# A change to a kernel

A Trainium2 kernel in raw Bass. Each change is traced through the code before it is run; then its result is given, and at the end why.

## The inputs

The reference program's inputs, by name, type and shape:

~~~text
x: float32 [128, 32, 128]
ctx_1024: float32 [128, 257, 128]
mask_1x1xSxS2_ik0: int32 [1, 1, 32, 257]
L0_xattn_Wq: float32 [128, 128]
L0_xattn_bq: float32 [128]
L0_xattn_Wk: float32 [128, 128]
L0_xattn_bk: float32 [128]
L0_xattn_Wv: float32 [128, 128]
L0_xattn_bv: float32 [128]
L0_xattn_Wo: float32 [128, 128]
L0_xattn_bo: float32 [128]
L0_attn_u_w: float32 [128, 384]
L0_attn_u_b: float32 [384]
L0_attn_v_w: float32 [128, 384]
L0_attn_v_b: float32 [384]
L0_attn_o_w: float32 [384, 128]
L0_attn_o_b: float32 [128]
L0_attn_pos_w: float32 [1, 64]
L0_attn_pos_b: float32 [64]
L0_attn_lw0: float32 [64, 64]
L0_attn_lb0: float32 [64]
L0_attn_lw1: float32 [64, 64]
L0_attn_lb1: float32 [64]
L0_attn_lw2: float32 [64, 64]
L0_attn_lb2: float32 [64]
L0_attn_out_w: float32 [64, 384]
L0_attn_out_b: float32 [384]
L0_ffn_gate_weight: float32 [8, 128]
L0_ffn_w_gate: float32 [8, 64, 128]
L0_ffn_w_up: float32 [8, 64, 128]
L0_ffn_w_down: float32 [8, 128, 64]
L0_ffn_ws_gate: float32 [128, 128]
L0_ffn_ws_up: float32 [128, 128]
L0_ffn_ws_down: float32 [128, 128]
L1_xattn_Wq: float32 [128, 128]
L1_xattn_bq: float32 [128]
L1_xattn_Wk: float32 [128, 128]
L1_xattn_bk: float32 [128]
L1_attn_W_in: float32 [512, 128]
L1_attn_conv_w: float32 [256, 1, 4]
L1_attn_conv_b: float32 [256]
L1_attn_W_x: float32 [33, 256]
L1_attn_W_dt: float32 [256, 1]
L1_attn_b_dt: float32 [256]
L1_attn_A_log: float32 [16]
L1_attn_D_param: float32 [256]
L1_attn_W_out: float32 [128, 256]
L1_attn_ln_g: float32 [256]
L1_attn_ln_b: float32 [256]
L1_ffn_P_w: float32 [64, 128]
L1_ffn_U1: float32 [12, 64]
L1_ffn_U2: float32 [12, 64]
L1_ffn_U3: float32 [12, 64]
L1_ffn_W1: float32 [12, 128, 128]
L1_ffn_W2: float32 [12, 128, 128]
L1_ffn_b2: float32 [12, 128]
~~~

## The kernel

This version passes the check below. Parts that the changes do not touch are left out, as marked.

~~~python
import numpy as np
from contextlib import ExitStack
import concourse.bass as bass
import concourse.mybir as mybir
F32 = mybir.dt.float32
BF16 = mybir.dt.bfloat16
I32 = mybir.dt.int32
ALU = mybir.AluOpType
ACT = mybir.ActivationFunctionType
AX = mybir.AxisListType
P = 128
NB, S, D = 128, 32, 128
S2 = 257
BT = P // S
T = NB // BT
BANK = 512
EPS = 1e-5
XH, XD = 16, 8
CH = 4
UN = 2 * BT
MASKED = -3.0e38
# ... lines 22 to 24 left out
    def sem(name):
        g.sems.append(nc.alloc_semaphore(f"{prefix}_{name}"))
        return g.sems[-1]
# ... lines 28 to 32 left out
def tensor_makers(nc, ctx, prefix):
    def sb(name, shape, dt=F32):
        return ctx.enter_context(nc.sbuf_tensor(f"{prefix}_{name}", shape, dt))
    def ps(name, shape, dt=F32):
        return ctx.enter_context(nc.psum_tensor(f"{prefix}_{name}", shape, dt))
    return sb, ps
# ... lines 39 to 47 left out
def norm_coefficients(nc, g, act, dve, step, w, width=D):
# ... lines 49 to 54 left out
    nc.vector.tensor_tensor(w[:, 1, :], v0, v1, ALU.add).then_inc(step, 1)
    nc.vector.tensor_tensor(w[:, 2, :], m0, m1, ALU.add).then_inc(step, 1)
    dve.wait_ge(step, 3)
    nc.vector.scalar_tensor_tensor(w[:, 3, :], w[:, 0, :], 0.25, w[:, 0, :], ALU.mult, ALU.mult).then_inc(step, 1)
    nc.vector.tensor_scalar(w[:, 1, :], w[:, 1, :], 1.0 / width, EPS, ALU.mult, ALU.add).then_inc(step, 1)
    dve.wait_ge(step, 5)
    nc.vector.tensor_tensor(w[:, 0, :], w[:, 1, :], w[:, 3, :], ALU.add).then_inc(step, 1)
# ... lines 62 to 72 left out
def stage_cross0(nc, g):
    scale = 1.0 / float(np.sqrt(XD))
    with ExitStack() as ctx:
        sem = sem_maker(nc, g, "x0")
        sb, ps = tensor_makers(nc, ctx, "x0")
        w_qkv = sb("w_qkv", [P, 3, D])
        w_o = sb("w_o", [P, D])
        w_om = sb("w_om", [P, CH, D])
        cols = sb("cols", [P, 3])
        bo_b = sb("bo_b", [P, D])
        bv_b = sb("bv_b", [P, P])
        out_bias = sb("out_bias", [P, D])
        one_col = sb("one_col", [P, 1])
# ... lines 86 to 94 stand in the diff
        qT = sb("qT", [P, P])
        qblk = [sb(f"qblk{p}", [P, BT * P]) for p in range(2)]
        kT = [sb(f"kT{p}", [P, BT * S2]) for p in range(2)]
        v = [sb(f"v{p}", [P, BT * 2 * D]) for p in range(2)]
        v_tail = [sb(f"v_tail{p}", [P, D]) for p in range(2)]
        neg_max = [sb(f"neg_max{p}", [P, BT * CH]) for p in range(2)]
        sums = [sb(f"sums{p}", [P, BT * CH]) for p in range(2)]
        probs = [sb(f"probs{p}", [P, BT * CH, S2]) for p in range(2)]
        rsum = sb("rsum", [P, BT * CH])
        pT = [sb(f"pT{p}", [P, BANK]) for p in range(4)]
        p_tail = sb("p_tail", [P, BT, P])
        o_raw = sb("o_raw", [P, BANK])
        o_norm = sb("o_norm", [P, CH, BT, S])
# ... lines 108 to 114 stand in the diff
        w_in, mask_in = sem("w_in"), sem("mask_in")
        ctx_in = [sem(f"ctx_in{p}") for p in range(2)]
        one_ready = sem("one_ready")
        prep_dve, prep_pe, ln_step = sem("prep_dve"), sem("prep_pe"), sem("ln_step")
        xn_ready, xnT_psum, xnT_sb = sem("xn_ready"), sem("xnT_psum"), sem("xnT_sb")
        qT_psum, q_sb, qblk_sb = sem("qT_psum"), sem("q_sb"), sem("qblk_sb")
        k_psum, k_sb = sem("k_psum"), sem("k_sb")
        tails_psum, tails_sb = sem("tails_psum"), sem("tails_sb")
        v_psum, v_sb = sem("v_psum"), sem("v_sb")
        scores_psum, max_sb, exp_sb = sem("scores_psum"), sem("max_sb"), sem("exp_sb")
        pT_psum, pT_sb, av_done = sem("pT_psum"), sem("pT_sb"), sem("av_done")
        ptail_psum, ptail_sb = sem("ptail_psum"), sem("ptail_sb")
        rsum_sb, r_psum = sem("rsum_sb"), sem("r_psum")
        ctx_last_sb, rsum_b_sb = sem("ctx_last_sb"), sem("rsum_b_sb")
        o_done, o_sb, on_sb = sem("o_done"), sem("o_sb"), sem("on_sb")
# ... lines 130 to 136 stand in the diff
            for q in range(XQ):
                src = g.dram["x"][q * QT * BT:(q + 1) * QT * BT].rearrange("(t b) s d -> (b s) t d", b=BT)
                sp.dma_start(g.x[:, q * QT:(q + 1) * QT, :], src).then_inc(x_in[q], 16)
            def load(t, p):
                sp.dma_start(ctx_t[p][:, :].rearrange("d (b k) -> d b k", b=BT),
# ... lines 142 to 149 left out
        def _(pool):
            def one(a, b):
                return one_col[:, :].unsqueeze(2).to_broadcast([P, a, b])
            def last_rows(t, p):
                pool.wait_ge(ctx_in[p], (t - p) * 8 + 16)
                if not (isinstance(t, int) and t == 0):
                    pool.wait_ge(tails_psum, t)
                rows = ctx_t[p][:, :].rearrange("d (b k) -> d b k", b=BT)[:, :, S2 - 1:S2]
                nc.gpsimd.tensor_tensor(ctx_last[:, :, :], rows.to_broadcast([P, BT, CH]), one(BT, CH), ALU.mult).then_inc(ctx_last_sb, 1)
            def add_bias(t):
                pool.wait_ge(xn_ready, t + 1)
                nc.gpsimd.tensor_tensor(g.x[:, t, :], g.x[:, t, :], out_bias[:, :], ALU.add).then_inc(biased, 1)
# ... lines 162 to 168 stand in the diff
                                        ALU.mult).then_inc(qblk_sb, 1)
            def spread_sums(t):
                pool.wait_ge(rsum_sb, t + 1)
                nc.gpsimd.tensor_tensor(rsum_b[:, :, :], rsum[:, :].unsqueeze(2).to_broadcast([P, BT * CH, S]),
                                        one(BT * CH, S), ALU.mult)\
# ... lines 174 to 192 left out
        def _(pe):
            mm, tr = nc.tensor.matmul, nc.tensor.transpose
            def fill_xnT(t):
                pe.wait_ge(xn_ready, t + 1)
                tr(m_ps[:, 0:P], xn[:, :], g.ident[:, :]).then_inc(xnT_psum, 1)
            def fill_qT(t):
                pe.wait_ge(xnT_sb, t + 1)
                mm(m_ps[:, P:2 * P], w_qkv[:, 0, :], xnT[:, :], start=True, stop=True).then_inc(qT_psum, 1)
            def fill_k(t, p, n):
                if n == 0:
                    pe.wait_ge(tails_sb, t * 2 + 2)
                else:
                    pe.wait_ge(k_sb, t * 2 + n)
                mm(m_ps[:, :], w_qkv[:, 1, :], ctx_t[p][:, n * BANK:(n + 1) * BANK], start=True, stop=True).then_inc(k_psum, 1)
            def fill_tails(t, p):
                pe.wait_ge(ctx_in[p], (t - p) * 8 + 16)
                mm(m_ps[:, 2 * P:2 * P + BT], w_qkv[:, 1, :], ctx_t[p][:, 2 * BANK:BT * S2], start=True, stop=True)
                pe.wait_ge(ctx_last_sb, t + 1)
                mm(m_ps[0:BT * CH, 3 * P:4 * P], ctx_last[:, :, :], w_qkv[:, 2, :], start=True, stop=True).then_inc(tails_psum, 1)
            def fill_v(t, p, n):
                pe.wait_ge(k_sb, t * 2 + 2)
                if n == 1:
                    pe.wait_ge(v_sb, t * 2 + 1)
                for j in range(4):
                    b, k = 2 * n + j // 2, j % 2
# ... lines 218 to 235 stand in the diff
                if not (isinstance(t, int) and t == 0 and u < 2):
                    pe.wait_ge(pT_sb, t * UN + u - 1)
                for j in range(2):
                    for k in range(2):
                        n = 2 * j + k
                        ins = tr(pT_ps[u % 2][:, n * P:(n + 1) * P], probs[p][:, 2 * u + j, k * P:(k + 1) * P],
                                 g.ident[:, :])
                ins.then_inc(pT_psum, 1)
            def attend(t, p, b):
                pe.wait_ge(pT_sb, t * UN + 2 * b + 2)
                if b == 0:
                    pe.wait_ge(v_sb, t * 2 + 2)
                if b == 0 and not (isinstance(t, int) and t == 0):
                    pe.wait_ge(o_sb, t)
                for k in range(2):
                    for c in range(CH):
                        q = slice(S * c, S * c + S)
                        n = 2 * (c % 2) + k
                        ins = mm(o_ps[q, b * P:(b + 1) * P], v[p][:, (2 * b + k) * D + S * c:(2 * b + k) * D + S * c + S],
                                 pT[(2 * b + c // 2) % 4][:, n * P:(n + 1) * P], start=(b == 0 and k == 0), stop=False,
                                 skip_group_check=True)
                ins.then_inc(av_done, 1)
            def attend_tail(t, p):
                pe.wait_ge(ptail_sb, t + 1)
                mm(o_ps[:, :], v_tail[p][:, :], p_tail[:, :, :], start=False, stop=True,
                   skip_group_check=True).then_inc(o_done, 1)
            def fill_ptail(p):
                tr(m_ps[0:BT * CH, P:2 * P], probs[p][:, :, S2 - 1], g.ident[:, :]).then_inc(ptail_psum, 1)
            def fill_r(t):
                pe.wait_ge(rsum_b_sb, t + 1)
                for b in range(BT):
                    ins = tr(m_ps[:, b * P:(b + 1) * P], rsum_b[:, b * CH:(b + 1) * CH, :], g.ident[:, :])
                ins.then_inc(r_psum, 1)
            def fill_out(t):
                pe.wait_ge(on_sb, t + 1)
                for h in range(CH):
                    ins = mm(m_ps[:, 0:D], o_norm[:, h, :, :], w_om[:, h, :], start=(h == 0), stop=(h == CH - 1))
# ... lines 273 to 316 stand in the diff
            fill_xnT(0)
            fill_qT(0)
            fill_tails(0, 0)
            pe.wait_ge(q_sb, 1)
# ... lines 321 to 332 stand in the diff
            fill_ptail(1)
            pe.wait_ge(ptail_sb, T)
            fill_r(T - 1)
            attend_tail(T - 1, 1)
            fill_out(T - 1)
        @block.scalar
        def _(act):
            def copy_k(t, p, n):
                act.wait_ge(k_psum, t * 2 + n + 1)
                nc.scalar.activation(kT[p][:, n * BANK:(n + 1) * BANK], m_ps[:, :], ACT.Identity,
                                     bias=cols[:, 1:2]).then_inc(k_sb, 1)
            def copy_v(t, p, n):
# ... lines 345 to 368 stand in the diff
            for n, name in enumerate(("bq", "bk", "bv")):
                nc.scalar.dma_start(cols[:, n:n + 1], g.dram[f"L0_xattn_{name}"].rearrange("(p a) -> p a", a=1)).then_inc(w_in, 16)
# ... lines 371 to 386 stand in the diff
                tile(i * 2 + 2, 0, True, True)
            tile(T - 1, 1, True, False)
            copy_o(T - 1)
        @block.vector
        def _(dve):
            vec = nc.vector
# ... lines 393 to 406 stand in the diff
                vec.tensor_tensor(v_tail[p][0:BT * CH, :].rearrange("r (c e) -> r c e", c=CH),
# ... lines 408 to 417 stand in the diff
                    dve.wait_ge(av_done, t * BT + u // 2 - 1)
                vec.tensor_copy(pT[u % 4][:, :], pT_ps[u % 2][:, :]).then_inc(pT_sb, 1)
            def copy_ptail(t):
                dve.wait_ge(ptail_psum, t + 1)
                vec.tensor_tensor(p_tail[0:BT * CH, :, :], m_ps[0:BT * CH, P:2 * P].unsqueeze(1).to_broadcast([BT * CH, BT, P]),
                                  tailmask[:, 0, :].unsqueeze(2).to_broadcast([BT * CH, BT, P]),
                                  ALU.mult).then_inc(ptail_sb, 1)
            def recip(t, p):
                dve.wait_ge(exp_sb, t * UN + UN)
                vec.reciprocal(rsum[:, :], sums[p][:, :]).then_inc(rsum_sb, 1)
            def normalise(t):
# ... lines 429 to 431 left out
                vec.tensor_tensor(o_norm[:, :, :, :], o_raw[:, :].rearrange(four, b=BT, h=CH),
                                  m_ps[:, :].rearrange(four, b=BT, h=CH), ALU.mult).then_inc(on_sb, 1)
            def add_out(t):
                dve.wait_ge(out_psum, t + 1)
                dve.wait_ge(biased, t + 1)
                vec.tensor_tensor(g.x[:, t, :], g.x[:, t, :], m_ps[:, 0:D], ALU.add).then_inc(x_sb, 1)
            def moments(t):
# ... lines 439 to 472 stand in the diff
            dve.wait_ge(w_in, 16 * W_LOADS)
            vec.tensor_copy(bv_b[:, :], cols[:, 2:3].to_broadcast([P, P])).then_inc(prep_dve, 1)
            vec.tensor_tensor(w_om[:, :, :], w_o[:, :].unsqueeze(1).to_broadcast([P, CH, D]),
                              headmask[:, :].unsqueeze(2).to_broadcast([P, CH, D]), ALU.mult).then_inc(prep_dve, 1)
            vec.memset(p_tail[:, :, :], 0.0).then_inc(prep_dve, 1)
            for p in range(2):
                vec.memset(v_tail[p][:, :], 0.0).then_inc(prep_dve, 1)
            vec.tensor_scalar(headmask_s[:, :], headmask[:, :], scale, None, ALU.mult).then_inc(prep_dve, 1)
            dve.wait_ge(mask_in, 16 * CH)
# ... lines 482 to 496 stand in the diff
            normalise(T - 1)
            add_out(T - 1)
            moments(T - 1)
            dve.wait_ge(stats_sb, T)
def split_row(vec, dve, done, base, src, masks, work, out):
# ... lines 502 to 512 left out
    run(vec.scalar_tensor_tensor(f, hi, masks[:, 1:2], f, ALU.mult, ALU.add))
    run(vec.tensor_copy(hi, rest))
    run(vec.scalar_tensor_tensor(f, hi, masks[:, 2:3], f, ALU.mult, ALU.add))
# ... lines 516 to 523 left out
def stage_mixer0(nc, g):
    with ExitStack() as ctx:
        sem = sem_maker(nc, g, "m0")
        sb, ps = tensor_makers(nc, ctx, "m0")
# ... lines 528 to 546 left out
        mult = sb("mult", [FR, E1])
        lnw = sb("lnw", [P, 4, T])
        xn, xnT = sb("xn", [P, D]), [sb(f"xnT{p}", [P, P]) for p in range(2)]
# ... lines 550 to 553 left out
        gT_out_ps = ps("gT_out_ps", [P, BANK])
        u_ps, v_ps = ps("u_ps", [P, BANK]), ps("v_ps", [P, BANK])
        f_ps = ps("f_ps", [P, BT, BANK])
        y_xT_ps = ps("y_xT_ps", [P, BANK])
        w_in, line, ln_step, ready, bias_step = sem("w_in"), sem("line"), sem("ln_step"), sem("ready"), sem("bias_step")
        xn_ready, xnT_psum, xnT_sb = sem("xn_ready"), sem("xnT_psum"), sem("xnT_sb")
# ... lines 560 to 568 left out
        def _(sp):
# ... lines 570 to 578 left out
            for b in range(BT):
                q = slice(b * S, b * S + S)
# ... lines 581 to 596 left out
        def before(t, n):
            return not isinstance(t, int) or t + n < T
        def after(t, n):
            return not isinstance(t, int) or t - n >= 0
# ... lines 601 to 609 left out
        def _(pe):
# ... lines 611 to 613 left out
            for n in range(5):
# ... lines 615 to 618 left out
                bias = [pos_w[:, 1, :], lb[:, 0, :], lb[:, 1, :], lb[:, 2, :], out_b[:, :]][n]
                mm(u_ps[0:S, 0:width], pos[:, :] if n == 0 else hT[:, :], rhs, start=True, stop=False)
                mm(u_ps[0:S, 0:width], ones1[:, 0:S], bias, start=False, stop=True).then_inc(line, 1)
# ... lines 622 to 627 left out
            def turn_xn(t):
                pe.wait_ge(xn_ready, t + 1)
                wait(pe, gated_sb, t - 2)
                wait(pe, xnT_sb, t)
                tr(y_xT_ps[:, E1:E1 + P], xn[:, :], g.ident[:, :]).then_inc(xnT_psum, 1)
            def to_v(t, p):
                pe.wait_ge(xnT_sb, t + 1)
                wait(pe, v_sb, t)
                mm(v_ps[:, 0:E1], xnT[p][:, :], w_uv[:, 1, :], start=True, stop=False)
                mm(v_ps[:, 0:E1], ones[:, :], uvb[:, E1:2 * E1], start=False, stop=True).then_inc(v_psum, 1)
            def to_u(t, p):
                wait(pe, u_sb, t)
                mm(u_ps[:, 0:E1], xnT[p][:, :], w_uv[:, 0, :], start=True, stop=False)
                mm(u_ps[:, 0:E1], ones[:, :], uvb[:, 0:E1], start=False, stop=True).then_inc(u_psum, 1)
            def transform(t):
                pe.wait_ge(v_sb, t + 1)
                for b in range(BT):
                    q = slice(b * S, b * S + S)
                    ins = mm(f_ps[0:FR, b, 0:E1], dft[q, :, :].rearrange("n m k -> n (m k)"), v[q, :], start=True, stop=True)
                ins.then_inc(sums_psum, 1)
            def back(t, nxt):
                pe.wait_ge(prod_sb, t * 2 + 2)
                if nxt:
                    pe.wait_ge(xnT_sb, t + 3)
# ... lines 652 to 687 left out
        def _(act):
            norm_coefficients(nc, g, act, None, ln_step, lnw)
            for n in range(4):
# ... lines 691 to 693 left out
                nc.scalar.activation(rr[:, n, 0:1], ss[:, n:n + 1], ACT.Sqrt, scale=1.0 / R0).then_inc(line, 1)
# ... lines 695 to 700 left out
            def copy_xnT(t, p):
                act.wait_ge(xnT_psum, t + 1)
                nc.scalar.activation(xnT[p][:, :], y_xT_ps[:, E1:E1 + P], ACT.Copy).then_inc(xnT_sb, 1)
            def copy_gT(t):
                act.wait_ge(gT_psum, t + 1)
                nc.scalar.activation(gT[:, :], gT_out_ps[:, 0:E1], ACT.Copy).then_inc(gT_sb, 1)
            def tile(t, p):
                if before(t, 1):
                    silu_v(t + 1)
                if before(t, 2):
                    copy_xnT(t + 2, p)
# ... lines 712 to 715 left out
            copy_xnT(0, 0)
            silu_v(0)
            silu_u(0, 0)
            copy_xnT(1, 1)
# ... lines 720 to 722 left out
        def _(pool):
            pool.wait_ge(w_in, 16 * N_LOADS)
            with pool.Fori(0, T // 2) as i:
                for p in range(2):
                    t = i * 2 + p
                    pool.wait_ge(xn_ready, t + 1)
                    nc.gpsimd.tensor_tensor(g.x[:, t, :], g.x[:, t, :], ob[:, :], ALU.add).then_inc(biased, 1)
        @block.vector
        def _(dve):
# ... lines 732 to 736 left out
            for n in range(4):
                k = n * ROUND
                dve.wait_ge(line, k + 3)
                vec.tensor_scalar(rr[:, n, 1:2], rr[:, n, 0:1], SRMS_EPS, None, ALU.add).then_inc(line, 1)
# ... lines 741 to 753 left out
            def norm(t):
                vec.tensor_scalar(xn[:, :], g.x[:, t, :], g.rstd[:, bass.ds(t, 1)], g.shift[:, bass.ds(t, 1)],
                                  ALU.mult, ALU.add).then_inc(xn_ready, 1)
# ... lines 757 to 766 left out
            def add_out(t):
                dve.wait_ge(out_psum, t + 1)
                dve.wait_ge(biased, t + 1)
                vec.tensor_tensor(g.x[:, t, :], g.x[:, t, :], gT_out_ps[:, E1:E1 + D], ALU.add).then_inc(x_sb, 1)
                dve.wait_ge(x_sb, t + 1)
                vec.bn_stats(g.bn[:, t, :], g.x[:, t, :]).then_inc(stats_sb, 1)
            def tile(t, p):
                products(t)
                if before(t, 3):
                    dve.wait_ge(xnT_psum, t + 3)
                    norm(t + 3)
# ... lines 778 to 781 left out
            norm(0)
            for t in (1, 2):
                dve.wait_ge(xnT_psum, t)
                norm(t)
# ... lines 786 to 788 left out
GT = 4
NG = T // GT
TOK = GT * P
NE, EI = 8, 64
# ... lines 793 to 797 left out
def wait(eng, sem, value):
    if not (isinstance(value, int) and value <= 0):
        eng.wait_ge(sem, value)
def top_lists(vec, run, alone, scores, rows, width, r):
    alone()
    for j in rows:
        run(vec.max(r["sorted"][:, j, :], scores[:, j, 0:width]), last=(j == rows[-1]))
def mark_top(vec, run, alone, scores, rows, r):
    alone()
    for j in rows:
        run(vec.match_replace(r["marked"][:, j, :], r["taken"][:, j, :], scores[:, j, :], TAKEN), last=(j == rows[-1]))
def take_top(vec, run, alone, scores, width, top, r):
    rows = range(scores.shape[1])
    top_lists(vec, run, alone, scores, rows, width, r)
    run(vec.tensor_copy(r["taken"][:, :, 0:top], r["sorted"][:, :, 0:top]))
    mark_top(vec, run, alone, scores, rows, r)
    run(vec.tensor_tensor(r["sel"], scores[:, :, 0:width], r["marked"][:, :, 0:width], ALU.not_equal))
def split_three(vec, run, value, parts, hi, rest):
    run(vec.tensor_copy(hi, value))
    run(vec.tensor_copy(parts[0], hi), last=False)
    run(vec.tensor_tensor(rest, value, hi, ALU.subtract))
    run(vec.tensor_copy(hi, rest))
    run(vec.tensor_copy(parts[1], hi), last=False)
    run(vec.tensor_tensor(parts[2], rest, hi, ALU.subtract))
def stage_experts0(nc, g):
    with ExitStack() as ctx:
        sem = sem_maker(nc, g, "e0")
        sb, ps = tensor_makers(nc, ctx, "e0")
# ... lines 826 to 830 left out
        xnT = [sb(f"xnT{p}", [P, TOK]) for p in range(2)]
        scores = sb("scores", [P, GT, NE + 8 - TOP0])
# ... lines 833 to 840 left out
        m_ps = ps("m_ps", [P, BANK])
        g_ps = [ps(f"g_ps{p}", [P, BANK]) for p in range(2)]
# ... lines 843 to 845 left out
        w_in, ln_step, pads = sem("w_in"), sem("ln_step"), sem("pads")
# ... lines 847 to 944 left out
        def _(dve):
            vec = nc.vector
            def norm(n):
                for k in range(GT):
                    t = n * GT + k
                    vec.tensor_scalar(xn[:, k, :], g.x[:, t, :], g.rstd[:, bass.ds(t, 1)], g.shift[:, bass.ds(t, 1)],
                                      ALU.mult, ALU.add).then_inc(xn_ready, 1)
            def copy_xT(n, p):
                dve.wait_ge(xT_psum, n + 1)
                vec.tensor_copy(xnT[p][:, :], m_ps[:, :]).then_inc(xT_sb, 1)
# ... lines 955 to 962 left out
            def routing_top(n):
                run, done = runner(n, 0)
                dve.wait_ge(scores_sb, n + 1)
                take_top(vec, run, lambda: dve.sem_inc(waited, 1), scores[:, :, :], NE, TOP0, r)
# ... lines 967 to 978 left out
            def copy_weights(n, p):
                dve.wait_ge(wT_psum, n + 1)
                vec.tensor_copy(weightT[p][0:3 * NE, :], m_ps[0:3 * NE, :]).then_inc(wT_sb, 1)
# ... lines 982 to 992 left out
            def add_out(n):
                dve.wait_ge(down, n * HC + HC)
                xs = g.x[:, bass.ds(n * GT, GT), :]
                vec.tensor_tensor(xs, xs, o_ps[:, :].rearrange("p (k d) -> p k d", k=GT), ALU.add).then_inc(x_sb, 1)
# ... lines 997 to 1015 left out
            vec.memset(scores[:, :, NE:], PAD).then_inc(pads, 1)
# ... lines 1017 to 1050 left out
def stage_cross1(nc, g):
    inv = 1.0 / 32.0
    with ExitStack() as ctx:
        sem = sem_maker(nc, g, "x1")
        sb, ps = tensor_makers(nc, ctx, "x1")
        w_q, w_k = sb("w_q", [P, D]), sb("w_k", [P, D])
        cols = sb("cols", [P, 2])
# ... lines 1058 to 1063 left out
        xnT, qT, qkT = ([sb(f"{n}{p}", [P, P]) for p in range(2)] for n in ("xnT", "qT", "qkT"))
        c = [sb(f"c{p}", [P, 1]) for p in range(2)]
        neg, bias = sb("neg", [P, 2, 2]), sb("bias", [P, 2])
        sums, rsum = sb("sums", [P, 2]), sb("rsum", [P, 2])
        probs = [sb(f"probs{p}", [P, S2]) for p in range(2)]
# ... lines 1069 to 1071 left out
        s_ps = [ps(f"s_ps{p}", [P, BANK]) for p in range(2)]
        w_in, ln_step = sem("w_in"), sem("ln_step")
        ctxT_in, ctx_in, last_in = ([sem(f"{n}{p}") for p in range(2)] for n in ("ctxT_in", "ctx_in", "last_in"))
        xn_ready, xT_psum, xT_sb, q_psum, q_sb = (sem(n) for n in ("xn_ready", "xT_psum", "xT_sb", "q_psum", "q_sb"))
        qk_psum, qk_sb, scores_psum, max_sb = (sem(n) for n in ("qk_psum", "qk_sb", "scores_psum", "max_sb"))
# ... lines 1077 to 1079 left out
        W_LOADS = 4
        @block.sync
        def _(sp):
# ... lines 1083 to 1086 left out
            def load_l(t, p):
                src = g.dram["ctx"][bass.ds(t * BT, BT)]
                sp.dma_start(ctx_l[p % 2][:, :, :], src[:, 2 * P:S2, :].rearrange("b k d -> k b d")).then_inc(last_in[p % 2], 16)
            sp.dma_start(w_q[:, :], g.dram["L1_xattn_Wq_T"]).then_inc(w_in, 16)
            sp.dma_start(w_k[:, :], g.dram["L1_xattn_Wk"]).then_inc(w_in, 16)
            sp.dma_start(cols[:, 0:1], g.dram["L1_xattn_bq"].rearrange("(p a) -> p a", a=1)).then_inc(w_in, 16)
            sp.dma_start(cols[:, 1:2], g.dram["L1_xattn_bk"].rearrange("(p a) -> p a", a=1)).then_inc(w_in, 16)
# ... lines 1094 to 1096 left out
            def step(t, p):
# ... lines 1098 to 1103 left out
                if p % 2 and inside(t) and inside(t + 4):
                    sp.wait_ge(scores_psum, t + 1)
# ... lines 1106 to 1113 left out
        def _(pe):
            mm, tr = nc.tensor.matmul, nc.tensor.transpose
            def step(t, n):
# ... lines 1117 to 1121 left out
                if inside(t + 2):
                    pe.wait_ge(xT_sb, t + 3)
                    wait(pe, q_sb, t + 2)
                    mm(q_ps[:, 0:P], w_q[:, :], xnT[p][:, :], start=True, stop=True).then_inc(q_psum, 1)
                if inside(t + 1):
                    pe.wait_ge(q_sb, t + 2)
                    wait(pe, qk_sb, (t + 1) * 2)
                    mm(k_ps[:, 0:P], w_k[:, :], qT[o][:, :], start=True, stop=True)
                    mm(k_ps[:, P:P + 1], qT[o][:, :], cols[:, 1:2], start=True, stop=True).then_inc(qk_psum, 1)
                if inside(t):
# ... lines 1132 to 1139 left out
                    ins.then_inc(scores_psum, 1)
                if inside(t - 1):
# ... lines 1142 to 1145 left out
                    tr(p_ps[0:1, 2 * P:3 * P], probs[o][:, 2 * P:S2], g.ident[:, :]).then_inc(pT_psum, 1)
# ... lines 1147 to 1163 left out
            pe.wait_ge(w_in, 16 * W_LOADS)
# ... lines 1165 to 1168 left out
        def _(act):
            def step(t, p):
                o = 1 - p
                if inside(t + 2):
                    act.wait_ge(q_psum, t + 3)
                    nc.scalar.activation(qT[p][:, :], q_ps[:, 0:P], ACT.Identity, bias=cols[:, 0:1]).then_inc(q_sb, 1)
                if inside(t + 3):
                    act.wait_ge(xT_psum, t + 4)
                    nc.scalar.activation(xnT[o][:, :], x_ps[:, 0:P], ACT.Copy).then_inc(xT_sb, 1)
# ... lines 1178 to 1182 left out
            act.wait_ge(w_in, 16 * W_LOADS)
# ... lines 1184 to 1186 left out
        def _(dve):
            vec = nc.vector
            def norm(t, p):
                vec.tensor_scalar(xn[p][:, :], g.x[:, t, :], g.rstd[:, bass.ds(t, 1)], g.shift[:, bass.ds(t, 1)],
                                  ALU.mult, ALU.add).then_inc(xn_ready, 1)
            def step(t, p):
# ... lines 1193 to 1201 left out
                if inside(t):
                    dve.wait_ge(scores_psum, t + 1)
                    vec.tensor_reduce(neg[:, p, 0:1], s_ps[p][:, 0:S2], AX.X, ALU.max, negate=True).then_inc(max_sb, 1)
                    dve.wait_ge(max_sb, t + 1)
# ... lines 1206 to 1215 left out
                if inside(t - 2):
                    dve.wait_ge(o_psum, t - 1)
                    dve.wait_ge(rsum_sb, t - 1)
                    vec.scalar_tensor_tensor(g.x[:, t - 2, :], o_ps[:, 0:D], rsum[:, p:p + 1], g.x[:, t - 2, :],
                                             ALU.mult, ALU.add).then_inc(x_sb, 1)
# ... lines 1221 to 1223 left out
DI, NS, TAPS = 256, 16, 4
# ... lines 1225 to 1234 left out
        sb = tensor_makers(nc, ctx, "sc")[0]
# ... lines 1236 to 1242 left out
def scan_inputs(nc, g, uz, dt, xd, a):
    with ExitStack() as ctx:
        sem = sem_maker(nc, g, "si")
        sb, ps = tensor_makers(nc, ctx, "si")
# ... lines 1247 to 1256 left out
        xnT = [sb(f"xnT{p}", [P, P]) for p in range(TAPS)]
# ... lines 1258 to 1263 left out
        w_in, stats, ln_step, prep = (sem(n) for n in ("w_in", "stats", "ln_step", "prep"))
# ... lines 1265 to 1270 left out
        W_LOADS = 8
# ... lines 1272 to 1310 left out
        def _(act):
            def step(t, p):
# ... lines 1313 to 1316 left out
                if inside(t + 2):
                    act.wait_ge(xT_psum, t + 3)
                    nc.scalar.activation(xnT[(p + 2) % TAPS][:, :], x_ps[:, 0:P], ACT.Copy).then_inc(xT_sb, 1)
                if inside(t - 2):
                    act.wait_ge(dt_sb, t - 1)
                    act.sem_inc(waited, 1)
# ... lines 1323 to 1336 left out
            nc.scalar.activation(a[:, :], a[:, :], ACT.Exp).then_inc(a_step, 1)
# ... lines 1338 to 1393 left out
def scan_states(nc, g, uz, dt, xd, a):
    with ExitStack() as ctx:
        sem = sem_maker(nc, g, "ss")
        sb, ps = tensor_makers(nc, ctx, "ss")
# ... lines 1398 to 1490 left out
        def _(dve):
# ... lines 1492 to 1508 left out
            def add(t, k, q):
# ... lines 1510 to 1566 left out
def scan_output(nc, g, uz, y):
    NGS = T // LN_Q
    with ExitStack() as ctx:
        sem = sem_maker(nc, g, "so")
        sb, ps = tensor_makers(nc, ctx, "so")
# ... lines 1572 to 1579 left out
        w_in, stats, ln_step = sem("w_in"), sem("stats"), sem("ln_step")
        du_sb, skip_sb, yn_sb, mul_sb, add_sb, v_sb = (sem(n) for n in ("du_sb", "skip_sb", "yn_sb", "mul_sb", "add_sb", "v_sb"))
        vT_psum, vT_sb, o_psum, x_sb, moments = (sem(n) for n in ("vT_psum", "vT_sb", "o_psum", "x_sb", "moments"))
        block = ctx.enter_context(nc.Block())
        W_LOADS = 4
# ... lines 1585 to 1653 left out
        def _(pe):
            mm, tr = nc.tensor.matmul, nc.tensor.transpose
            def turn(n, p):
                pe.wait_ge(v_sb, n + 1)
                wait(pe, vT_sb, n * 2)
                for j in range(LN_Q):
                    for c in range(DB):
                        ins = tr(t_ps[:, j // 2, (j % 2 * DB + c) * P:(j % 2 * DB + c + 1) * P],
                                 v[p][:, j, c * P:(c + 1) * P], g.ident[:, :])
                ins.then_inc(vT_psum, 1)
# ... lines 1664 to 1685 left out
def stage_experts1(nc, g):
    with ExitStack() as ctx:
        sem = sem_maker(nc, g, "e1")
        sb, ps = tensor_makers(nc, ctx, "e1")
# ... lines 1690 to 1695 left out
        xnT = [sb(f"xnT{p}", [P, TOK]) for p in range(2)]
        xaT = sb("xaT", [MA, TOK])
        rows = GT * NR
# ... lines 1699 to 1708 left out
        m_ps, n_ps = ps("m_ps", [P, BANK]), ps("n_ps", [P, BANK])
        w_ps = [ps(f"w_ps{k}", [P, BANK]) for k in range(3)]
        h_ps, y_ps, o_ps = ps("h_ps", [P, BANK]), ps("y_ps", [P, BANK]), ps("o_ps", [P, BANK])
        w_in, ln_step, ready = sem("w_in"), sem("ln_step"), sem("ready")
# ... lines 1713 to 1717 left out
        W_LOADS = 6
# ... lines 1719 to 1735 left out
        def _(pe):
# ... lines 1737 to 1769 left out
            def bias(n, p):
# ... lines 1771 to 1838 left out
        def _(dve):
            vec = nc.vector
            def norm(n):
                for k in range(GT):
                    t = n * GT + k
                    vec.tensor_scalar(xn[:, k, :], g.x[:, t, :], g.rstd[:, bass.ds(t, 1)], g.shift[:, bass.ds(t, 1)],
                                      ALU.mult, ALU.add).then_inc(xn_ready, 1)
# ... lines 1846 to 1906 left out
            def scale(n, p, j):
# ... lines 1908 to 1962 left out
        g.dram = dram
# ... lines 1964 to 1966 left out
        sb = tensor_makers(nc, ctx, "all")[0]
# ... lines 1968 to 2027 left out
def kernel(**inputs):
# ... lines 2029 to 2039 left out
    rows = {"gate": ("w_gate", "ws_gate"), "up": ("w_up", "ws_up")}
# ... lines 2041 to 2050 left out
    dram = {k: nc.dram_tensor(k, v.shape, mybir.dt.from_np(v.dtype), kind="ExternalInput").ap()
            for k, v in arrays.items()}
# ... lines 2053 to 2055 left out
~~~

## The check

Each version is built for the chip and then run in the instruction-level simulator with its race detector on. The run must end, and the outputs must be finite and agree with the reference within bounds. A version can fail by a data race, a semaphore race, a deadlock, NaN or inf, wrong values, a read of memory that it has not written, or a refusal by the build. The simulator fills memory that was never written with NaN and refuses most reads of bytes that still belong to an earlier tile. The race detector takes semaphore waits and drains, with what follows from them, as order. Queue order serves between TensorE's matmuls and transposes, except in the row-tile case below; on another engine it does not order a compute instruction's write after an earlier compute instruction's read, whatever the distance. It also counts as data races, when nothing orders them, two engines on one PSUM bank and 32-partition quadrant, reads included; two matmuls from different row tiles of one tiling mode into one bank and quadrant; and two Pool instructions in which different Q7 cores both read or both write the same 16 partitions, the cores being counted from each operand's start partition. A wait on an engine's compute instruction covers its earlier compute instructions. Most reads of SBUF or PSUM bytes last written under another tensor's name are refused, padding included.

## Change 1, to the kernel above

~~~diff
--- before.py
+++ after.py
@@ -86,9 +86,8 @@
         headmask = sb("headmask", [P, CH])
         headmask_s = sb("headmask_s", [P, CH])
         tailmask = sb("tailmask", [BT * CH, 2, CH])
-        onehot = sb("onehot", [P, P], BF16)
         mask_i = sb("mask_i", [P, S2], I32)
-        mask_b = sb("mask_b", [P, S2], BF16)
+        mask_b = sb("mask_b", [P, S2])
         ctx_t = [sb(f"ctx_t{p}", [P, BT * S2]) for p in range(2)]
         xn = sb("xn", [P, D])
         xnT = sb("xnT", [P, P])
@@ -108,7 +107,7 @@
         ctx_last = sb("ctx_last", [P, BT, CH])
         rsum_b = sb("rsum_b", [P, BT * CH, S])
         lnw = sb("lnw", [P, 4, T])
-        s_ps = [ps(f"s_ps{p}", [P, 2, BANK]) for p in range(2)]
+        s_ps = ps("s_ps", [P, CH, BANK])
         pT_ps = [ps(f"pT_ps{p}", [P, BANK]) for p in range(2)]
         o_ps = ps("o_ps", [P, BANK])
         m_ps = ps("m_ps", [P, BANK])
@@ -130,7 +129,8 @@
         biased = sem("biased")
         out_psum, x_sb, stats_sb = sem("out_psum"), sem("x_sb"), sem("stats_sb")
         x_in, x_stats = [sem(f"x_in{q}") for q in range(XQ)], sem("x_stats")
-        W_LOADS = 12
+        waited_dve = sem("waited_dve")
+        W_LOADS = 11
         block = ctx.enter_context(nc.Block())
         @block.sync
         def _(sp):
@@ -162,7 +162,7 @@
             def spread_queries(t, p):
                 pool.wait_ge(q_sb, t + 1)
                 if not (isinstance(t, int) and t < 2):
-                    pool.wait_ge(scores_psum, (t - 1) * UN)
+                    pool.wait_ge(scores_psum, (t - 1) * BT)
                 nc.gpsimd.tensor_tensor(qblk[p][:, :].rearrange("p (b h s) -> p b h s", b=BT, h=CH),
                                         qT[:, :].rearrange("p (b s) -> p b s", b=BT).unsqueeze(2).to_broadcast([P, BT, CH, S]),
                                         headmask_s[:, :].unsqueeze(1).unsqueeze(3).to_broadcast([P, BT, CH, S]),
@@ -218,18 +218,16 @@
                     ins = mm(m_ps[:, j * D:(j + 1) * D], ctx_t[p][:, b * S2 + k * P:b * S2 + k * P + P],
                              w_qkv[:, 2, :], start=True, stop=True)
                 ins.then_inc(v_psum, 1)
-            def scores(t, p, u):
-                if u == 0:
+            def scores(t, p, b):
+                if b == 0:
                     pe.wait_ge(qblk_sb, t + 1)
                     pe.wait_ge(tails_sb, t * 2 + 2)
                     pe.wait_ge(k_sb, t * 2 + 2)
-                b = u // 2
-                rows = [slice(S * c, S * c + S) for c in (2 * (u % 2), 2 * (u % 2) + 1)]
-                for j in range(2):
-                    mm(s_ps[u % 2][:, j, 0:S2], qblk[p][rows[j], b * P:(b + 1) * P], kT[p][rows[j], b * S2:(b + 1) * S2],
-                       start=True, stop=False)
-                for j in range(2):
-                    ins = mm(s_ps[u % 2][:, j, 0:S2], onehot[rows[j], :], mask_b[rows[j], :], start=False, stop=True)
+                if not (isinstance(t, int) and t == 0 and b == 0):
+                    pe.wait_ge(max_sb, (t * BT + b) * CH)
+                for c in range(CH):
+                    q = slice(S * c, S * c + S)
+                    ins = mm(s_ps[:, c, 0:S2], qblk[p][q, b * P:(b + 1) * P], kT[p][q, b * S2:(b + 1) * S2], start=True, stop=True)
                 ins.then_inc(scores_psum, 1)
             def turn(t, p, u):
                 pe.wait_ge(exp_sb, t * UN + u + 1)
@@ -273,44 +271,46 @@
                 ins.then_inc(out_psum, 1)
             def tile(t, p, prev, nxt):
                 for u in range(UN):
-                    scores(t, p, u)
-                    if u >= 3 and u % 2 == 1:
-                        attend(t, p, (u - 3) // 2)
-                    elif u == 1 and prev:
-                        attend(t - 1, 1 - p, BT - 1)
-                    if u >= 1:
-                        turn(t, p, u - 1)
+                    b = u // 2
+                    if u % 2 == 0:
+                        scores(t, p, b)
+                    if u >= 2:
+                        turn(t, p, u - 2)
                     elif prev:
-                        turn(t - 1, 1 - p, UN - 1)
+                        turn(t - 1, 1 - p, UN - 2 + u)
+                    if u >= 4 and u % 2 == 0:
+                        attend(t, p, b - 2)
+                    elif u % 2 == 0 and prev:
+                        attend(t - 1, 1 - p, b + 2)
                     if u == 0:
+                        fill_v(t, p, 1)
+                    if u == 1:
                         pe.wait_ge(v_sb, t * 2 + 2)
                         if nxt:
                             fill_xnT(t + 1)
                         if prev:
                             fill_ptail(1 - p)
-                    if u == 1 and prev:
+                    if u == 2 and prev:
                         if nxt:
                             pe.wait_ge(xnT_sb, t + 2)
                         pe.wait_ge(ptail_sb, t)
+                        attend_tail(t - 1, 1 - p)
                         fill_r(t - 1)
-                        attend_tail(t - 1, 1 - p)
-                    if u == 3:
+                    if u == 4:
                         if prev:
                             fill_out(t - 1)
                         if nxt:
                             fill_qT(t + 1)
                             fill_tails(t + 1, 1 - p)
-                    if u == 4 and nxt:
+                    if u == 5 and nxt:
                         if prev:
                             pe.wait_ge(x_sb, t)
                         pe.wait_ge(q_sb, t + 2)
                         fill_k(t + 1, 1 - p, 0)
-                    if u == 5 and nxt:
+                    if u == 6 and nxt:
                         fill_k(t + 1, 1 - p, 1)
-                    if u == 6 and nxt:
+                    if u == 7 and nxt:
                         fill_v(t + 1, 1 - p, 0)
-                    if u == 7 and nxt:
-                        fill_v(t + 1, 1 - p, 1)
             pe.wait_ge(prep_dve, 7)
             mm(m_ps[:, 0:D], bv_b[:, :], w_o[:, :], start=True, stop=True).then_inc(prep_pe, 1)
             pe.wait_ge(prep_dve, 8)
@@ -321,12 +321,13 @@
             fill_k(0, 0, 0)
             fill_k(0, 0, 1)
             fill_v(0, 0, 0)
-            fill_v(0, 0, 1)
             tile(0, 0, False, True)
             with pe.Fori(0, T // 2 - 1) as i:
                 tile(i * 2 + 1, 1, True, True)
                 tile(i * 2 + 2, 0, True, True)
             tile(T - 1, 1, True, False)
+            turn(T - 1, 1, UN - 2)
+            attend(T - 1, 1, BT - 2)
             turn(T - 1, 1, UN - 1)
             attend(T - 1, 1, BT - 1)
             pe.wait_ge(x_sb, T - 1)
@@ -345,24 +346,41 @@
                 act.wait_ge(v_psum, t * 2 + n + 1)
                 nc.scalar.activation(v[p][:, n * BANK:(n + 1) * BANK], m_ps[:, :], ACT.Copy).then_inc(v_sb, 1)
             def exps(t, p, u):
-                act.wait_ge(max_sb, t * UN + u + 1)
+                act.wait_ge(max_sb, (t * UN + u) * 2 + 2)
                 for j in range(2):
                     n = 2 * u + j
-                    ins = nc.scalar.activation(probs[p][:, n, :], s_ps[u % 2][:, j, 0:S2], ACT.Exp,
+                    ins = nc.scalar.activation(probs[p][:, n, :], probs[p][:, n, :], ACT.Exp, scale=-1.0,
                                                bias=neg_max[p][:, n:n + 1], accum_out=sums[p][:, n:n + 1])
                 ins.then_inc(exp_sb, 1)
+            def copy_xnT(t):
+                act.wait_ge(xnT_psum, t + 1)
+                nc.scalar.activation(xnT[:, :], m_ps[:, 0:P], ACT.Copy).then_inc(xnT_sb, 1)
+            def copy_q(t):
+                if not (isinstance(t, int) and t == 0):
+                    act.wait_ge(qblk_sb, t)
+                act.wait_ge(qT_psum, t + 1)
+                nc.scalar.activation(qT[:, :], m_ps[:, P:2 * P], ACT.Identity, bias=cols[:, 0:1]).then_inc(q_sb, 1)
             def copy_o(t):
                 act.wait_ge(o_done, t + 1)
                 nc.scalar.activation(o_raw[:, :], o_ps[:, :], ACT.Copy).then_inc(o_sb, 1)
             def tile(t, p, prev, nxt):
                 for u in range(UN):
                     exps(t, p, u)
-                    if u == 1 and prev:
+                    if u == 0:
+                        copy_v(t, p, 1)
+                    if u == 1 and nxt:
+                        if prev:
+                            act.wait_ge(ptail_sb, t)
+                        copy_xnT(t + 1)
+                    if u == 2 and prev:
                         copy_o(t - 1)
-                    if u in (4, 5) and nxt:
-                        copy_k(t + 1, 1 - p, u - 4)
-                    if u in (6, 7) and nxt:
-                        copy_v(t + 1, 1 - p, u - 6)
+                    if u == 4 and nxt:
+                        act.wait_ge(tails_sb, (t + 2) * 2)
+                        copy_q(t + 1)
+                    if u in (5, 6) and nxt:
+                        copy_k(t + 1, 1 - p, u - 5)
+                    if u == 7 and nxt:
+                        copy_v(t + 1, 1 - p, 0)
             for n, name in enumerate(("Wq", "Wk", "Wv")):
                 nc.scalar.dma_start(w_qkv[:, n, :], g.dram[f"L0_xattn_{name}_T"]).then_inc(w_in, 16)
             nc.scalar.dma_start(w_o[:, :], g.dram["L0_xattn_Wo_T"]).then_inc(w_in, 16)
@@ -371,16 +389,17 @@
             nc.scalar.dma_start(bo_b[:, :], g.dram["L0_xattn_bo"].rearrange("(a n) -> a n", a=1).to_broadcast([P, D])).then_inc(w_in, 16)
             nc.scalar.dma_start(headmask[:, :], g.dram["c_headmask"]).then_inc(w_in, 16)
             nc.scalar.dma_start(tailmask[:, :, :], g.dram["c_tailmask"]).then_inc(w_in, 16)
-            nc.scalar.dma_start(onehot[:, :], g.dram["c_onehot"]).then_inc(w_in, 16)
             for c in range(CH):
                 nc.scalar.dma_start(mask_i[S * c:S * c + S, :], g.dram["mask"]).then_inc(mask_in, 16)
             nc.scalar.dma_start(g.ident[:, :], g.dram["c_ident"]).then_inc(w_in, 16)
             norm_coefficients(nc, g, act, None, ln_step, lnw)
             act.wait_ge(w_in, 16 * W_LOADS)
+            copy_xnT(0)
+            act.wait_ge(tails_sb, 2)
+            copy_q(0)
             copy_k(0, 0, 0)
             copy_k(0, 0, 1)
             copy_v(0, 0, 0)
-            copy_v(0, 0, 1)
             tile(0, 0, False, True)
             with act.Fori(0, T // 2 - 1) as i:
                 tile(i * 2 + 1, 1, True, True)
@@ -393,14 +412,6 @@
             def norm(t):
                 vec.tensor_scalar(xn[:, :], g.x[:, t, :], g.rstd[:, bass.ds(t, 1)], g.shift[:, bass.ds(t, 1)],
                                   ALU.mult, ALU.add).then_inc(xn_ready, 1)
-            def copy_xnT(t):
-                dve.wait_ge(xnT_psum, t + 1)
-                vec.tensor_copy(xnT[:, :], m_ps[:, 0:P]).then_inc(xnT_sb, 1)
-            def copy_q(t):
-                if not (isinstance(t, int) and t == 0):
-                    dve.wait_ge(qblk_sb, t)
-                dve.wait_ge(qT_psum, t + 1)
-                vec.tensor_scalar(qT[:, :], m_ps[:, P:2 * P], cols[:, 0:1], None, ALU.add).then_inc(q_sb, 1)
             def copy_tails(t, p):
                 dve.wait_ge(tails_psum, t + 1)
                 vec.tensor_scalar(kT[p][:, 2 * BANK:BT * S2], m_ps[:, 2 * P:2 * P + BT], cols[:, 1:2], None, ALU.add).then_inc(tails_sb, 1)
@@ -408,10 +419,13 @@
                                   m_ps[0:BT * CH, 3 * P:4 * P].rearrange("r (c e) -> r c e", c=CH),
                                   tailmask[:, 1, :].unsqueeze(2).to_broadcast([BT * CH, CH, S]),
                                   ALU.mult).then_inc(tails_sb, 1)
-            def maxes(t, p, u):
-                dve.wait_ge(scores_psum, t * UN + u + 1)
-                vec.tensor_reduce(neg_max[p][:, 2 * u:2 * u + 2], s_ps[u % 2][:, :, 0:S2], AX.X, ALU.max,
-                                  negate=True).then_inc(max_sb, 1)
+            def maxes(t, p, b):
+                dve.wait_ge(scores_psum, t * BT + b + 1)
+                dve.sem_inc(waited_dve, 1)
+                for c in range(CH):
+                    n = b * CH + c
+                    vec.tensor_tensor_reduce(probs[p][:, n, :], s_ps[:, c, 0:S2], mask_b[:, :], -1.0, -MASKED,
+                                             ALU.add, ALU.min, neg_max[p][:, n:n + 1]).then_inc(max_sb, 1)
             def copy_pT(t, u):
                 dve.wait_ge(pT_psum, t * UN + u + 1)
                 if not (isinstance(t, int) and t == 0 and u < 4):
@@ -439,34 +453,33 @@
                 dve.wait_ge(x_sb, t + 1)
                 vec.bn_stats(g.bn[:, t, :], g.x[:, t, :]).then_inc(stats_sb, 1)
             def tile(t, p, prev, nxt):
-                if nxt:
-                    norm(t + 1)
                 for u in range(UN):
-                    maxes(t, p, u)
+                    if u % 2 == 0:
+                        maxes(t, p, u // 2)
                     if u == 0 and prev:
+                        recip(t - 1, 1 - p)
+                        copy_pT(t - 1, UN - 2)
+                    if u == 0 and nxt:
+                        norm(t + 1)
+                    if u == 1 and prev:
                         copy_pT(t - 1, UN - 1)
-                    if u >= 1:
-                        copy_pT(t, u - 1)
-                    if u == 0:
-                        if nxt and prev:
-                            dve.wait_ge(ptail_psum, t)
-                        if nxt:
-                            copy_xnT(t + 1)
-                        if prev:
-                            copy_ptail(t - 1)
-                            recip(t - 1, 1 - p)
-                    if u == 2 and prev:
+                        copy_ptail(t - 1)
+                    if u in (2, 3, 6, 7):
+                        copy_pT(t, u - 2)
+                    if u == 3 and prev:
                         normalise(t - 1)
-                    if u == 3:
+                    if u == 4:
                         if nxt:
                             dve.wait_ge(tails_psum, t + 2)
                         if prev:
                             add_out(t - 1)
                         if nxt:
-                            copy_q(t + 1)
                             copy_tails(t + 1, 1 - p)
-                    if u == 5 and prev:
-                        moments(t - 1)
+                    if u == 5:
+                        copy_pT(t, 2)
+                        copy_pT(t, 3)
+                        if prev:
+                            moments(t - 1)
             arrived_stats(nc, g, dve, x_in, x_stats)
             norm_coefficients(nc, g, None, dve, ln_step, lnw)
             norm(0)
@@ -482,15 +495,13 @@
             vec.tensor_scalar(mask_b[:, :], mask_i[:, :], 0, MASKED, ALU.is_equal, ALU.mult).then_inc(prep_dve, 1)
             dve.wait_ge(prep_pe, 1)
             vec.tensor_tensor(out_bias[:, :], m_ps[:, 0:D], bo_b[:, :], ALU.add).then_inc(prep_dve, 1)
-            copy_xnT(0)
-            dve.wait_ge(tails_psum, 1)
-            copy_q(0)
             copy_tails(0, 0)
             tile(0, 0, False, True)
             with dve.Fori(0, T // 2 - 1) as i:
                 tile(i * 2 + 1, 1, True, True)
                 tile(i * 2 + 2, 0, True, True)
             tile(T - 1, 1, True, False)
+            copy_pT(T - 1, UN - 2)
             copy_pT(T - 1, UN - 1)
             copy_ptail(T - 1)
             recip(T - 1, 1)
~~~

### Trace

1. Hunks, in order.
- `onehot` goes; `mask_b` becomes fp32 (SBUF per partition: -256 + 514 bytes, small).
- `s_ps` is one 4-bank tensor; PSUM is 4+2+1+1 = 8 banks.
- `waited_dve` is new; `W_LOADS` is 11.
- Pool's `spread_queries` waits on `(t - 1) * BT`.
- `scores` runs per b, four row tiles, with a `max_sb` wait.
- PE `tile` is reordered: turns lag by two, `fill_v(...,1)` moves to u=0 of its own tile, and fills shift.
- ACT: `exps` reads `probs` in place, takes `copy_xnT` and `copy_q`, and its copies shift.
- DVE: `maxes` uses `tensor_tensor_reduce`, and `tile` is reordered.
- Prologue and epilogue follow.

2. Constants. Loads on `w_in`: Wq, Wk, Wv, Wo, three `cols`, `bo_b`, `headmask`, `tailmask`, `ident` = 11, equal to `W_LOADS`. `prep_dve` still counts 7 at `mask_b` and 8 at `out_bias`.

3. Mask values. `mask_i[S*c:S*c+S]` holds the mask rows for every c, and score partitions are (h, s) from `qblk`'s "(b h s)", so row 32h+s needs mask row s. They match. With init 3e38 and min, read as (in0 op0 in1) times scale, the output is -(s+m) and `neg_max` is -max. `scale=-1.0` with the bias gives s+m-max. A masked entry is about -3e38, finite, and exp gives 0; a fully masked row gives -3e38+3e38, again finite. The Trainium skill does not say the argument order of this builder; the reading is the natural one.

4. Operands. `s_ps` is the only PSUM tensor input and `mask_b` is in SBUF, so the limit of one PSUM tensor input on VectorE holds; all start at partition 0. Does `maxes` read `mask_b` before the DVE write lands? `pe.wait_ge(prep_dve, 7)` precedes the `prep_pe` increment, and DVE does `dve.wait_ge(prep_pe, 1)`. Ordered.

5. `s_ps` reuse. `scores(t,b)` waits `max_sb >= (4t+b)*4`; each b adds 4. For t=0,b=1 that is 4; t=5,b=2: 88; t=31,b=3: 508. All earlier reads have ended. The four row tiles write separate banks c, so there is no row-tile clash in one bank.

6. `exps(t,u)` waits `(8t+u)*2+2`, which is 16t+2u+2 and covers n=2u+1. t=0,u=0: 2; t=31,u=7: 512, the final count.

7. `probs[p]` now has DVE as first writer. Could `maxes(t)` overwrite what PE reads for t-2? `copy_pT(t-2,7)` waited for the last turn and `copy_ptail(t-2)` waited `ptail_psum`, both in tile t-1 on DVE. ACT's exps of t-2 precede those through `exp_sb`. `sums[p]` is read by `recip(t-2)` in tile t-1, before the `maxes` that releases `exps(t)`. Closed.

8. pT ring. DVE copies 0,1 at u=2,3; 2,3 at u=5; 4,5 at u=6,7; 6,7 at the next u=0,1. PE turns 0..5 run at u=2..7. `turn(t,4)` waits `pT_sb 8t+3`, met at DVE u=5. `copy_pT(t,4)` waits `av_done 4t+1`, i.e. `attend(t,0)` at PE u=4, which needs `pT_sb 8t+2` from DVE u=3. `attend(t,1)` at u=6 needs 8t+4, from DVE u=5. `copy_pT(t,6)` needs 4t+2, from PE u=6. No cycle.

9. `m_ps` is one bank read by two engines, so each handoff matters. For a middle tile t:
- u=0: `fill_v(t,1)` waits `v_sb 2t+1` (ACT's u=7 of t-1); ACT copies it, giving 2t+2.
- u=1: PE waits `v_sb 2t+2`, then `fill_xnT`, `fill_ptail`. DVE reads after `ptail_psum`; ACT does `act.wait_ge(ptail_sb, t)` before `copy_xnT`. The two readers are serial and neither overlaps the fills.
- u=2: PE waits `xnT_sb t+2` and `ptail_sb t`, then `fill_r`.
- u=4: `fill_out` waits `on_sb`; `fill_qT` and `fill_tails` follow. DVE waits `tails_psum t+2` before `add_out` and `copy_tails`; ACT waits `tails_sb (t+2)*2`, hence after both.
- u=5: `fill_k` waits `tails_sb`, `x_sb t`, `q_sb t+2`, so every reader is done. u=6 waits `k_sb`, u=7 waits `k_sb 2(t+1)+2`.

10. Removed DVE wait on `xnT_psum`: does `norm(t+1)` overwrite `xn` while PE transposes it for t? DVE waited `tails_psum t+1` at u=4 of tile t-1 (for t=0, `copy_tails(0,0)` waits 1). Matmuls complete in program order, and `fill_tails` comes after `fill_xnT`. Closed. `xnT`: ACT rewrites it after `xnT_psum t+2`, later than `fill_qT(t)` on PE. `qT`: `copy_q(t)` keeps `qblk_sb >= t`.

11. Other reuse. `qblk[p]` for t waits `(t-1)*4`, all four scores of t-2. `v[1-p]` for t+1 is written after `v_psum`, which PE signals after `attend(t-1,3)` at u=2. `v_tail` and `kT` tails are written after `tails_psum t+2`, later than `attend_tail(t-1)`. `attend(t,0)` waits `o_sb t`, from `copy_o` at ACT u=2.

12. First trip. ACT: `copy_xnT(0)`, `tails_sb 2`, `copy_q(0)`; PE: `q_sb 1`, then `fill_k`. In tile 0, `fill_xnT(1)` is alone in the bank until `fill_qT(1)` waits `xnT_sb 2`. DVE's `out_bias` read is closed by `pe.wait_ge(prep_dve, 8)`.

13. Last trip. PE does turn 6, attend 2, turn 7, attend 3; DVE copies 6, 7, then `copy_ptail`, `recip`. `attend(T-1,2)` needs `pT_sb 8(T-1)+6`, given at u=7. `x_sb T-1` comes from u=4. It drains.

14. Cyclic waits in a middle tile. DVE u=0: `maxes(t,0)` needs `scores(t,0)`, which needs `max_sb 16t`; `recip` needs exps of t-1, already issued; `norm(t+1)` then frees PE u=1. `rsum` reuse: the pool read for t-2 precedes `rsum_b_sb` and `fill_r`, and DVE waits `tails_psum` after that.

15. Left out: SP's waits in `load` (lines 142 to 149) and Pool's loop order. `fill_v(t,1)` reads `ctx_t[p]` later than before; whether the reload covers it cannot be read. Nothing printed contradicts it.

16. `waited_dve` is only incremented by DVE and never waited on in the stage; no wait can be met ambiguously.

17. Weighing: no printed line gives a fault. The riskiest new access is ACT's `m_ps` read beside DVE's, closed by `act.wait_ge(ptail_sb, t)` and `act.wait_ge(tails_sb, (t + 2) * 2)`. What risk remains lies in the unseen reload wait and in the new reduce instruction. The forecast is a pass.

Verdict before the run: it passes the check (chance of passing: 83 in 100).

### Result

The version passed the check. It also gave the right result on a Trainium2 chip.

## Why change 1 passed

A near version failed with a data race:

~~~text
PsumBankConflict: PSUM bank conflict (core 0): Activation READ(x0_m_ps) and the earlier DVE READ(x0_m_ps) both use PSUM bank 7, partitions 0-31, and nothing orders them: the earlier instruction is DVE instruction #51 and engine Activation is only synchronized with DVE instructions through #49.
Prior Instruction I-1261 : DVE TensorTensor out=[dt.float32@x0_v_tail0_set:[[128, 16], [1, 128]]] in=[dt.float32@x0_m_ps_set+384:[[512, 16], [1, 128]], dt.float32@x0_tailmask_set+4:[[8, 16], [1, 4], [0, 32]]] op=AluOpType.mult  update:S[x0_tails_sb]++1
[cut]
~~~

From that version to this one:

~~~diff
--- before.py
+++ after.py
@@ -371,10 +371,10 @@
                     if u == 1 and nxt:
                         if prev:
-                            act.wait_ge(ptail_psum, t)
+                            act.wait_ge(ptail_sb, t)
                         copy_xnT(t + 1)
                     if u == 2 and prev:
                         copy_o(t - 1)
                     if u == 4 and nxt:
-                        act.wait_ge(tails_psum, t + 2)
+                        act.wait_ge(tails_sb, (t + 2) * 2)
                         copy_q(t + 1)
                     if u in (5, 6) and nxt:
@@ -396,5 +396,5 @@
             act.wait_ge(w_in, 16 * W_LOADS)
             copy_xnT(0)
-            act.wait_ge(tails_psum, 1)
+            act.wait_ge(tails_sb, 2)
             copy_q(0)
             copy_k(0, 0, 0)
~~~

`x0_m_ps` fills PSUM bank 7, and ACT already read it in `copy_k` and `copy_v`. This change moves two more reads from DVE to ACT: ACT now runs `copy_xnT` and `copy_q`, while DVE keeps `copy_tails`, `copy_ptail` and `add_out`. The message and the Trainium skill's PSUM page state the deciding rule: two engines may not be in one bank and 32-partition quadrant unordered, two reads included.

Waiting for PE is too weak. The near version had `act.wait_ge(tails_psum, 1)`. That increment also releases DVE's `copy_tails(0, 0)`, so nothing orders the two engines' reads. The message names DVE instruction #51, the `v_tail0` multiply, with Activation synchronized only through #49. The ACT instruction is not printed; it is likely `copy_q(0)`.

This version has `act.wait_ge(tails_sb, 2)`. `copy_tails(0, 0)` increments `tails_sb` twice, the second time on that very multiply, so ACT reads after both DVE reads. In the loop `act.wait_ge(tails_sb, (t + 2) * 2)` does the same for `copy_tails(t + 1, 1 - p)` and for the earlier `add_out(t - 1)`; `act.wait_ge(ptail_sb, t)` puts `copy_xnT(t + 1)` behind `copy_ptail(t - 1)`. Whether those two weaker loop waits fail alone is not run.

Before the change DVE made all these reads itself.

The trace in hindsight. The forecast was right. Step 9 decided it, with step 12 for the first trip: two readers of `m_ps`, serialized by `ptail_sb` and `tails_sb`. Recounted values agree: 11 loads on `w_in`, 88 and 508 for `scores`, 512 for the last `exps`, and `8t+3` and `4t+1` in the `pT` ring. Step 3 assumed the argument order of `tensor_tensor_reduce`; the pass and the right chip result settle that doubt. Step 15 left the unseen reload wait for `ctx_t` open, and the simulator pass reports no race there.

To carry over. When reads of a shared PSUM bank and 32-partition quadrant move to another engine, check that each new reader and the other engine's reader are ordered by a wait, or a drain with what follows from it, that covers the earlier reader's completion, for example a wait made directly or by PE before the matmul, and not only by a wait on the matmul's semaphore, in the prologue as well as in the loop.
